# A change to a kernel

A Trainium2 kernel in raw Bass. Each change is traced through the code before it is run; then its result is given, and at the end why.

## The kernel

This version passes the check below. Parts that the changes do not touch are left out, as marked.

~~~python
from contextlib import ExitStack
import numpy as np
import concourse.bass as bass
import concourse.mybir as mybir
F32 = mybir.dt.float32
I32 = mybir.dt.int32
BF16 = mybir.dt.bfloat16
ALU = mybir.AluOpType
ACT = mybir.ActivationFunctionType
AX = mybir.AxisListType.X
ds = bass.ds
P = 128
N, D = 3125, 256
C = D // P
# ... lines 15 to 17 left out
NT = -(-N // P)
NP = NT * P
# ... lines 20 to 22 left out
EG = 4
BT = 2 * EG
NB = -(-E // (P * BT))
# ... lines 26 to 33 stand in the diff
KW = WN * ETY
NPASS = -(-N // (2 * WN))
ERAW = -(-ET // P)
UN, CG = 6, 3
# ... lines 38 to 43 stand in the diff
NCK = -(-NG // CG)
RW = 2 * WN
CR = CG * RW
HALF_AT = 5
H_OF = (2 * (HALF_AT + 1) * UN, NHG - 2 * (HALF_AT + 1) * UN)
H_AT = (0, H_OF[0])
HW = max(H_OF)
EARLY = 5
EARLY_AT = HALF_AT + 3
# ... lines 53 to 61 left out
EPS_LN, EPS_ATTN = 1e-5, 1e-6
# ... lines 63 to 69 left out
def build(nc, a, out):
    def scratch(name, shape, dt=F32):
        return nc.dram_tensor(name, shape, dt, kind="Internal").ap()
    kv_d = scratch("kv_scratch", (NP + NS * P, 2 * D))
# ... lines 74 to 79 stand in the diff
    x_d = a["x"]
    q_rows = q_d.rearrange("n (t d) -> (n t) d", d=D)
    with ExitStack() as ctx:
        def sb(name, shape, dt=F32):
            return ctx.enter_context(nc.sbuf_tensor(name, shape, dt))
        class Arena:
            def __init__(self, name, size):
                self.t, self.size, self.at = sb(name, [P, size]), size, 0
            def reset(self, at=0):
                self.at = at
            def take(self, *shape):
                n = int(np.prod(shape))
                v = self.t[:, self.at:self.at + n]
                self.at += n
                assert self.at <= self.size, self.at
                if len(shape) == 2:
                    return v.rearrange("p (a b) -> p a b", b=shape[1])
                if len(shape) == 3:
                    return v.rearrange("p (a b c) -> p a b c", b=shape[1], c=shape[2])
                if len(shape) == 4:
                    return v.rearrange("p (a b c d) -> p a b c d", b=shape[1], c=shape[2], d=shape[3])
                return v
        ident = sb("ident", [P, P])
        identb = sb("identb", [P, P], BF16)
# ... lines 104 to 109 stand in the diff
        wr = sb("wr", [P, D])
        br = sb("br", [P, 1])
        b1c = sb("b1c", [P, C])
# ... lines 113 to 118 left out
        nhalf = sb("nhalf", [P, NT])
# ... lines 120 to 134 left out
        tail_i = sb("tail_i", [P, 2], I32)
# ... lines 136 to 142 stand in the diff
        wall = big.take(NTY, C, 3 * D)
# ... lines 144 to 204 left out
# ... lines 205 to 219 stand in the diff
# ... lines 220 to 224 left out
        xr = edge.take(2, D)
        edge.reset()
        big.reset()
# ... lines 228 to 234 stand in the diff
        oneh = edge.take(RING, 2, P)
# ... lines 236 to 240 left out
# ... lines 241 to 246 stand in the diff
# ... lines 247 to 262 left out
# ... lines 263 to 268 stand in the diff
# ... lines 269 to 272 left out
        base_p = edge.take(2, 2)
        slot_p, in_p, tail_f = (edge.take(2) for _ in range(3))
# ... lines 275 to 280 stand in the diff
# ... lines 281 to 284 left out
# ... lines 285 to 292 stand in the diff
# ... lines 293 to 309 left out
        psum = ctx.enter_context(nc.psum_tensor("ps", [P, 8 * 512], F32))
        ps = [psum[:, i * 512:(i + 1) * 512] for i in range(8)]
        hslot = [psum[:, i * 1024:(i + 1) * 1024] for i in range(2)]
        stage_sems, stage_no, settled = [], [0], [None]
        def sem(name):
            stage_sems.append(nc.alloc_semaphore(name=f"s{stage_no[0]}_{name}"))
            return stage_sems[-1]
        def pair(name):
            return [sem(f"{name}0"), sem(f"{name}1")]
# ... lines 319 to 330 left out
            def at(self, d):
                j = self.k + d
                v = Tile(self.i + j // 2, j % 2, self.n)
                return None if isinstance(v.t, int) and not 0 <= v.t < self.n else v
# ... lines 335 to 337 left out
        def seen(eng, event, tile, unit=1):
            if tile is not None and isinstance(event, list):
                eng.wait_ge(event[tile.k], unit * (tile.i + 1))
            elif tile is not None:
                eng.wait_ge(event, tile.t + 1)
        def seen_all(eng, event, n, unit=1):
            seen(eng, event, Tile((n - 1) // 2, (n - 1) % 2, n), unit)
            seen(eng, event, Tile((n - 2) // 2, (n - 2) % 2, n), unit)
# ... lines 346 to 360 left out
        def at_least(eng, event, count):
            if count > 0:
                eng.wait_ge(event, count)
# ... lines 364 to 376 left out
        s_end, s_fresh = sem("tables_and_mix_stored"), sem("table_semaphores_cleared")
# ... lines 378 to 381 left out
        s_edges, s_types, s_x, s_w, s_wq, s_bd, s_vec = (sem(n) for n in (
# ... lines 383 to 390 left out
        s_var, s_rstd, s_pri = sem("variances"), sem("rstds"), sem("blocks_scaled")
# ... lines 392 to 397 left out
# ... lines 398 to 412 stand in the diff
        with nc.Block() as block:
            @block.sync
            def _(sp):
# ... lines 416 to 469 left out
                for t in range(ETY):
                    sp.dma_start(q_d[N:NP, t * D:(t + 1) * D], rows[LAST:P, NT - 1, :]).then_inc(s_padst, 16)
                def load_x(t):
# ... lines 473 to 476 left out
                    sp.dma_start(xr[0:n, t.k, :], x_d[t.t * P:t.t * P + n, :]).then_inc(m_xin[t.k], 16)
                def keep_mix(t):
# ... lines 479 to 484 stand in the diff
# ... lines 485 to 490 left out
# ... lines 491 to 496 stand in the diff
                seen_all(sp, g_qout, NS, 16)
                sp.sem_inc(s_end, 1)
            @block.gpsimd
            def _(pool):
# ... lines 501 to 504 left out
                pool.memset(rows[:, NT - 1, :], 0.0).then_inc(s_clear, 1)
# ... lines 506 to 575 left out
                def store_q(t):
                    if t is None:
                        return
# ... lines 579 to 608 stand in the diff
            def _(act):
# ... lines 610 to 675 left out
                act.wait_ge(s_vec, 16 * N_VEC)
                def centre(t):
                    if t is None:
# ... lines 679 to 685 stand in the diff
                    if t is None:
                        return
                    seen(act, m_q, t)
                    seen(act, m_exp, t.at(-2))
                    act.activation(qmin[:, t.k, :], ps[2][:, 0:D], ACT.Relu, scale=-1.0).then_inc(m_min, 1)
                    seen(act, m_kf, t.at(-2))
                    seen(act, m_min, t)
                    act.activation(qexp[:, t.k, :], qmin[:, t.k, :], ACT.Exp, scale=-1.0).then_inc(m_exp, 1)
                def affine(t):
# ... lines 695 to 721 stand in the diff
            def _(pe):
                pe.wait_ge(s_const, 1)
                pe.wait_ge(s_tyf, 1)
                pe.transpose(ps[7][:, 0:NT], typ_t[0:NT, :], ident[0:NT, 0:NT]).then_inc(s_tyT, 1)
# ... lines 726 to 853 left out
                def mix_q(t):
# ... lines 855 to 861 left out
                    ins.then_inc(m_q, 1)
                def mix_t(t):
# ... lines 864 to 867 left out
                    seen(pe, m_kf, t)
                    seen(pe, m_tx, t.at(-1))
                    for ch in range(C):
# ... lines 871 to 907 stand in the diff
# ... lines 908 to 910 left out
# ... lines 911 to 920 stand in the diff
# ... lines 921 to 1027 left out
                def scaled_blocks():
                    dve.wait_ge(s_bias, 16 * N_BIAS)
# ... lines 1030 to 1036 stand in the diff
                            r = slice(hf * HP, (hf + 1) * HP)
# ... lines 1038 to 1042 left out
                    dve.sem_inc(s_pri, 1)
# ... lines 1044 to 1130 left out
                cm = Chain(dve, vmx)
# ... lines 1132 to 1145 left out
                def attend(t):
# ... lines 1147 to 1157 left out
                                         ALU.mult))
# ... lines 1159 to 1194 stand in the diff
            got = [sem(f"rows_in{k}") for k in range(RING)]
# ... lines 1196 to 1201 left out
            mk, mxd, mT, mr, mB, sbt, exd, zz, ws = (sem(n) for n in (
                "marked", "maxima", "maxima_turned", "maxima_known", "maxima_spread", "subtracted", "exponentials",
# ... lines 1204 to 1210 stand in the diff
                "fb_v_in", "fb_messages", "fb_sums", "fb_added", "fb_row_index", "fb_step", "fb_step_2", "fb_step_3"))
# ... lines 1212 to 1223 left out
# ... lines 1224 to 1229 stand in the diff
                return eng.value_load(npass_i[0:1, 0:1], min_val=1, max_val=NPASS)
            @block.sync
            def _(sp):
# ... lines 1233 to 1238 left out
                def keys(b):
# ... lines 1240 to 1242 left out
                    at_least(sp, ab, 2 * (b - KRING) + 2)
                    rows_b = key_d[BT * b:BT * (b + 1), :].rearrange("(u h k) c -> h u (k c)", u=2, h=2)
# ... lines 1245 to 1250 stand in the diff
                q_window(1)
                keys(1)
                for b in range(1, NB):
# ... lines 1254 to 1261 stand in the diff
# ... lines 1262 to 1268 left out
            def _(pool):
# ... lines 1270 to 1298 left out
# ... lines 1299 to 1304 stand in the diff
# ... lines 1305 to 1323 left out
            def _(act):
# ... lines 1325 to 1365 left out
                def keep_sums(g):
# ... lines 1367 to 1369 left out
# ... lines 1370 to 1381 stand in the diff
# ... lines 1382 to 1413 left out
# ... lines 1414 to 1419 stand in the diff
                        act.wait_ge(fb_b, 16 * 2 * BT * (b + 1))
                        settle(act)
                        act.dma_start(v_d[ds(b, 1), :, :].rearrange("b p (k d) -> p (b k) d", d=D),
                                      kv[:, 0:2, :, :].rearrange("p s k d -> p (s k) d")[:, :, D:2 * D]).then_inc(fb_d, 16)
# ... lines 1424 to 1429 left out
            def _(pe):
# ... lines 1431 to 1474 left out
                def turn_maxima(b):
# ... lines 1476 to 1479 left out
                    pe.transpose(ps[1][:, 0:P], mx[:, b % 2, :], ident[:, :]).then_inc(mT, 1)
                def spread_maxima(b):
# ... lines 1482 to 1485 left out
                    pe.matmul(mB_ps, mall[0:TH, b:b + 1].to_broadcast([TH, P]), ident[0:TH, 0:TH],
                              start=True, stop=True).then_inc(mB, 1)
                def turn_bases(k):
# ... lines 1489 to 1497 stand in the diff
# ... lines 1498 to 1502 left out
# ... lines 1503 to 1511 stand in the diff
# ... lines 1512 to 1538 left out
# ... lines 1539 to 1544 stand in the diff
                    pe.matmul(mB_ps, fb_mT[0:TH, :].to_broadcast([TH, P]), ident[0:TH, 0:TH],
# ... lines 1546 to 1563 left out
            def _(dve):
# ... lines 1565 to 1604 left out
                def subtract(b):
# ... lines 1606 to 1642 left out
# ... lines 1643 to 1649 stand in the diff
                    chain(dve.tensor_tensor(slot_p[0:HW, :], base_p[0:HW, 1, :], base_p[0:HW, 0, :], ALU.subtract))
                    chain(dve.tensor_scalar(in_p[0:HW, :], slot_p[0:HW, :], 1.0, None, ALU.is_ge))
                    chain(dve.scalar_tensor_tensor(in_p[0:HW, :], slot_p[0:HW, :], float(WN), in_p[0:HW, :], ALU.is_lt,
# ... lines 1653 to 1684 left out
                def search(chain, step, k):
# ... lines 1686 to 1691 left out
                    elif step < 4 + NT:
# ... lines 1693 to 1698 stand in the diff
# ... lines 1699 to 1703 left out
                    subtract(b - 1)
# ... lines 1705 to 1712 stand in the diff
# ... lines 1713 to 1741 left out
# ... lines 1742 to 1747 stand in the diff
# ... lines 1748 to 1822 left out
# ... lines 1823 to 1837 stand in the diff
            ga_in, xn_in = ([sem(f"{n}{k}") for k in range(GR)] for n in ("agg_in", "xn_in"))
            ad, st3, v3, r3, g1, gs, st4, v4, r4, x3d, rwd, gt = (sem(n) for n in (
                "with_xn", "gnn_stats", "gnn_var", "gnn_rstd", "gained", "summed", "ffn_stats", "ffn_var", "ffn_rstd",
# ... lines 1841 to 1845 left out
            rows, cols = rows_c, cols_c
# ... lines 1847 to 1878 left out
            def _(sp):
                sp.wait_ge(s_fresh, 1)
                sp.wait_ge(s_zrow, 1)
                sp.wait_ge(ue, NG)
                def load_part(i):
# ... lines 1884 to 1890 stand in the diff
                    elif i < len(MIX_PARTS) + C + 2:
# ... lines 1892 to 1897 stand in the diff
                                 agg_d[at:at + H_OF[part] * WN, :].rearrange("(p s) d -> p s d", s=WN)[:, 0, :]
                                 ).then_inc(s_head[part], 16)
# ... lines 1900 to 1905 left out
# ... lines 1906 to 1911 stand in the diff
                    full = sum(1 for ck in range(ck0, chunks_through(k)) if chunk_groups(ck) == CG)
                    if full:
                        sp.dma_start(agg_d[W_AT + ck0 * CR:W_AT + (ck0 + full) * CR, :].rearrange("(c p) d -> p c d", p=CR),
                                     keep[0:CR, k % 2, 0:full, :]).then_inc(ck_st[k % 2], 16)
                    else:
                        n = chunk_groups(ck0) * RW
                        sp.dma_start(agg_d[W_AT + ck0 * CR:W_AT + ck0 * CR + n, :], keep[0:n, k % 2, 0, :]).then_inc(ck_st[k % 2], 16)
                    if k == HALF_AT + 1:
                        for i in range(2):
# ... lines 1921 to 1926 stand in the diff
                        store_totals(0, s_earlyst)
                        sp.wait_ge(sc_first, EARLY_AT)
                        sp.wait_ge(sc_second, EARLY_AT)
                        for t in range(GR):
                            load_xn(t)
                for i in range(2):
                    sp.wait_ge(ck_st[i], 16 * ((NU + 1 - i) // 2))
                load_heads(1)
# ... lines 1935 to 1942 left out
                for t in range(NT):
                    n = P if t < NT - 1 else LAST
                    sp.wait_ge(out_ok, t + 1)
                    sp.dma_start(out[t * P:t * P + n, :], rows[0:n, t, :]).then_inc(out_st, 16)
                sp.wait_ge(out_st, 16 * NT)
            @block.gpsimd
# ... lines 1949 to 1954 stand in the diff
                def load_tails(part):
                    pool.indirect_dma_start(tails[0:H_OF[part], part, :], None, agg_d[0:AR if part else W_HALF, :],
                                            bass.IndirectOffsetOnAxis(ap=tail_i[0:H_OF[part], part:part + 1], axis=0)
                                            ).then_inc(s_tails[part], 16)
# ... lines 1959 to 1977 left out
                def root(t, ready, mv, rs, done):
                    if not 0 <= t < NT:
                        return
                    pool.wait_ge(ready, t + 1)
                    pool.tensor_scalar(rs[:, t % 3, 1:2], mv[:, t % 3, 1:2], EPS_LN, None, ALU.add).then_inc(done, 1)
# ... lines 1983 to 1993 stand in the diff
                root(0, v4, mv4, rs4, r4)
                for i in range(2):
                    pool.wait_ge(ck_st[i], 16 * ((NU + 1 - i) // 2))
# ... lines 1997 to 2012 left out
            def _(act):
# ... lines 2014 to 2035 left out
                def gelu(p, q):
                    w = nodes_in(p)
                    at_least(act, y_in, period(p - 1)[0] if p else 0)
                    act.wait_ge(h_ps, p * NQ + q + 1)
                    for j in range(FS):
                        f = q * FS + j
                        ins = act.activation(fh[:, p % 2, f, 0:w], hslot[q % 2][:, j * GT * P:j * GT * P + w],
                                             ACT.Gelu_apprx_tanh, bias=fb1[:, f:f + 1])
                    ins.then_inc(hd, 1)
# ... lines 2045 to 2153 left out
            def _(dve):
# ... lines 2155 to 2167 left out
                def gnn_stats(i):
                    dve.wait_ge(ad, i + 1)
                    dve.bn_stats(sm3[:, i % 3, :], ga[:, i % GR, :]).then_inc(st3, 1)
                def gnn_var(i):
                    dve.wait_ge(st3, i + 1)
                    at_least(dve, r3, 2 * (i - 2))
                    dve.bn_aggr(mv3[:, i % 3, :], sm3[:, i % 3, :]).then_inc(v3, 1)
                def gained(i):
                    dve.wait_ge(v3, i + 1)
                    at_least(dve, rwd, i - 2)
# ... lines 2178 to 2183 stand in the diff
                                             ALU.add).then_inc(gs, 1)
                def ffn_stats(i):
                    dve.wait_ge(gs, i + 1)
                    dve.bn_stats(sm4[:, i % 3, :], gb[:, i % 3, :]).then_inc(st4, 1)
                def ffn_var(i):
                    dve.wait_ge(st4, i + 1)
                    at_least(dve, r4, 2 * (i - 2))
                    dve.bn_aggr(mv4[:, i % 3, :], sm4[:, i % 3, :]).then_inc(v4, 1)
# ... lines 2192 to 2242 left out
                for k in range(NU):
# ... lines 2244 to 2247 left out
                    scale(dve, k, 1).then_inc(sc_second, 1)
# ... lines 2249 to 2255 stand in the diff
                    normalise_pair(i)
# ... lines 2257 to 2359 left out
~~~

## The check

Each version is built for the chip and then run in the instruction-level simulator with its race detector on. The run must end, and the outputs must be finite and agree with the reference within bounds. A version can fail by a data race, a semaphore race, a deadlock, NaN or inf, wrong values, a read of memory that it has not written, or a refusal by the build. The simulator fills memory that was never written with NaN and refuses most reads of bytes that still belong to an earlier tile.

## Change 1, to the kernel above

~~~diff
--- before.py
+++ after.py
@@ -26,8 +26,8 @@
 ET = NB * BT
 NG = ET // EG
 NHG = 2 * NG
-RING = 7
-RING_BIG = RING - 1
+RING = 6
+RING_BIG = RING
 QRING = 4
 KRING = 2
 WN = 21
@@ -38,6 +38,7 @@
 MIX_PARTS = [(t, min(2, NT - t)) for t in range(0, NT, 2)]
 HP = P // 2
 SEARCH_AT = 6
+MIX_FROM = [2 + 3 * m // 2 for m in range(NT)]
 SEARCH_STEPS = 4 + NT + 4
 SELECT_STEPS = 1 + C + 1 + 4
 NU = -(-NG // UN)
@@ -74,6 +75,8 @@
     q_d = scratch("q_scratch", (NP + NS * P, ETY * D))
     xn_d = scratch("xn_scratch", (NP, D))
     mix_d = scratch("mix_scratch", (NP, D))
+    x1_d = scratch("mix_x1_scratch", (NT, P, D))
+    x2_d = scratch("mix_x2_scratch", (NP, D))
     agg_d = scratch("agg_scratch", (AR, D))
     v_d = scratch("edge_v_scratch", (NB, P, BT * D))
     key_d = scratch("key_scratch", (ET, P), BF16)
@@ -104,6 +107,8 @@
         ones = sb("ones", [P, P])
         wmix = sb("wmix", [P, 4 * C * D])
         wqT, w1T, w2T = (wmix[:, i * C * D:(i + 1) * C * D].rearrange("p (c o) -> p c o", c=C) for i in range(3))
+        x1e = wmix[:, 0:2 * D].rearrange("p (k d) -> p k d", d=D)
+        x2e = wmix[:, 3 * C * D:3 * C * D + 2 * D].rearrange("p (k d) -> p k d", d=D)
         vec_names = ["L0_gnn_ln_g", "L0_gnn_ln_b", "L0_mix_ln2_g", "L0_mix_ln2_b", "L0_mix_b2", "L0_ffn_b2",
                      "L0_mix_ln1_g", "L0_mix_ln1_b"]
         vecs = {n: sb("v_" + n, [P, D]) for n in vec_names}
@@ -136,7 +141,7 @@
         node_i3 = sb("node_i3", [P, NT], I32)
         step_f = sb("step_f", [P, NHG])
         big = Arena("big", NG * C * 2 * KW + RING_BIG * EG * 2 * D)
-        edge = Arena("edge", 7808)
+        edge = Arena("edge", 7992)
         rows_1 = big.take(NT, D + 1)
         rows = rows_1[:, :, 0:D]
         cols = big.take(C, NP)
@@ -205,15 +210,12 @@
         tx = big.take(2, D)
         xh = big.take(2, D)
         x1T = big.take(3, D)
-        hT = big.take(2, D)
         assert big.at <= rel_end
         big.reset(xs_at)
-        x2m = big.take(2, D)
         mo = big.take(2, D)
         den = big.take(2, H)
-        sts, mvs, rss = big.take(4, 6), big.take(4, 2), big.take(4, 2)
+        sts, mvs, rss = big.take(2, 6), big.take(2, 2), big.take(2, 2)
         nmr = big.take(2)
-        x1g = big.take(3, D)
         assert big.at <= mix_end
         tab_at = edge.at
         lane_of = edge.take(NT, P // 2).rearrange("p a b -> p (a b)").bitcast(BF16).rearrange("p (t m) -> p t m", m=P)
@@ -228,7 +230,7 @@
         ustore = big.take(NG, C, 2 * KW)
         kv_at = big.at
         kv = big.take(RING_BIG, EG, 2 * D)
-        kv_slots = [kv[:, s, :, :] for s in range(RING_BIG)] + [wmix[:, :].rearrange("p (k d) -> p k d", k=EG)]
+        kv_slots = [kv[:, s, :, :] for s in range(RING_BIG)]
         keyr = edge.take(KRING, P * 2).rearrange("p a b -> p (a b)").bitcast(BF16).rearrange("p (b u j) -> p b u j", u=2, j=2 * P)
         ohT = edge.take(2, 2 * P)
         dist = edge.take(2 * P)
@@ -241,6 +243,10 @@
         neg_key = edge.take(ET)
         iota_m, iota_mi = edge.take(64), edge.take(64).bitcast(I32)
         gap = edge.take(4, 64)
+        base_f = edge.take(NHG + 1)
+        hTe = edge.take(D)
+        x2s = edge.take(6)
+        assert edge.at <= NT * D + 32
         edge.reset()
         big.reset()
         fb_s = big.take(ET, H)
@@ -263,6 +269,7 @@
         fb_v = big.take(BT, D)
         fb_oh = big.take(BT, KW + 1)
         rows_c = edge.take(NT, D)
+        edge.take(32)
         selT = edge.take(C, ETY, P)
         sel96 = edge.take(TH)
         mneg = edge.take(1)
@@ -275,6 +282,7 @@
         node_f, last_f, cnt_f, is_head, no_row = (edge.take(NT) for _ in range(5))
         last_i, cnt_i = (edge.take(NT).bitcast(I32) for _ in range(2))
         junk = edge.take(NHG)
+        same_last = edge.take(NHG)
         edge.reset()
         big.reset(kv_at)
         fw1 = big.take(C, F)
@@ -285,8 +293,9 @@
         FSP_FREE = max(g for g in range(NG) if g % RING == (big.at - 1 - kv_at) // (EG * 2 * D)) + 1
         zrow = big.take(D)
         same_h = [vecs[name][0:HW, 0:NHG] for name in ("L0_mix_ln1_g", "L0_mix_ln1_b")]
-        same_t = [vecs[name][0:HW, 0:NHG] for name in ("L0_mix_ln2_g", "L0_mix_ln2_b")]
-        base_f = vecs["L0_mix_b2"][:, 0:NHG + 1]
+        x2v = vecs["L0_mix_ln1_g"][:, NHG:NHG + 2 * NT].rearrange("p (t k) -> p t k", k=2)
+        x2r = vecs["L0_mix_ln1_b"][:, NHG:NHG + NT]
+        same_t = [vecs["L0_mix_ln2_b"][0:HW, 0:NHG], same_last[0:HW, :]]
         heads, tails, total = wqT, w1T, w2T
         big.reset()
         cols_c = big.take(C, NP)
@@ -398,15 +407,15 @@
         g_T, g_Tc, g_w, g_kv, g_kvc, g_q, g_qc, g_qp, g_qpc = (
             sem(n) for n in ("g_T", "g_Tc", "g_weights", "g_kv", "g_kvc", "g_q", "g_qc", "g_qp", "g_qpc"))
         m_st = pair("mix_stored")
-        m_q, m_min, m_exp, m_kf, m_t, m_tx, m_r1, m_rs, m_xh, m_T, m_x1, m_h, m_g, m_y, m_c, m_r2, m_out = (
+        m_q, m_min, m_exp, m_kf, m_t, m_tx, m_r1, m_rs, m_xh, m_T, m_x1, m_out = (
             sem(n) for n in ("mix_q", "mix_min", "mix_exp", "mix_kf", "mix_t", "mix_tx", "mix_rstd_1", "mix_shift", "mix_xh",
-                             "mix_turned", "mix_x1", "mix_h", "mix_gelu", "mix_y", "mix_stats_2", "mix_rstd_2", "mix_out"))
+                             "mix_turned", "mix_x1", "mix_x_added"))
+        m_x1st = pair("mix_x1_stored")
         m_xin = pair("mix_x_in")
-        vmx, pmx, m_xg = sem("mix_step"), sem("mix_pool_step"), sem("mix_x1_gained")
+        vmx, pmx = sem("mix_step"), sem("mix_pool_step")
         N_VEC = 5
         mix_vecs = ["L0_mix_b2", "L0_mix_ln2_g", "L0_mix_ln2_b", "L0_gnn_ln_b"]
-        mix_vecs += [name for name in vec_names if name in ("L0_mix_ln1_g", "L0_mix_ln1_b")]
-        late_vecs = [name for name in vec_names if name not in mix_vecs]
+        late_vecs = [name for name in vec_names if name not in mix_vecs + ["L0_mix_ln1_g", "L0_mix_ln1_b"]]
         N_BIAS, N_LATE = 2 * NTY + len(mix_vecs) + 1, len(late_vecs) + 3
         PARTS, BY_DVE = (0, 5, 10, 15, NT), 10
         N_ROWS = 2 + len(vec_names) + 2
@@ -479,6 +488,8 @@
                     load_x(t.at(1))
                     seen(sp, m_out, t)
                     sp.dma_start(mix_d[t.t * P:(t.t + 1) * P, :], mo[:, t.k, :]).then_inc(m_st[t.k], 16)
+                    seen(sp, m_x1, t)
+                    sp.dma_start(x1_d[t.t, :, :], x1T[:, t.t % 3, :]).then_inc(m_x1st[t.k], 16)
                     if t.t == 2:
                         for name in late_vecs:
                             sp.dma_start(vecs[name][:, :], a[name].rearrange("(r d) -> r d", r=1).to_broadcast([P, D])
@@ -491,6 +502,7 @@
                 load_x(Tile(0, 0, NT))
                 flat(NT, keep_mix)
                 seen_all(sp, m_st, NT, 16)
+                seen_all(sp, m_x1st, NT, 16)
                 sp.wait_ge(s_late, 16 * N_LATE)
                 sp.wait_ge(s_padst, 16 * (ETY + ERAW))
                 sp.sem_inc(s_end, 1)
@@ -579,30 +591,20 @@
                     seen(pool, g_qpc, t)
                     pool.indirect_dma_start(q_d[:, :], where(t), tab_q[:, t.k, :], None).then_inc(g_qout[t.k], 16)
                 cm = Chain(pool, pmx)
-                def roots(t, ready, done, n):
+                def roots(t, ready, done):
                     if t is None:
                         return
                     seen(pool, ready, t)
-                    j = 2 * n + t.k
+                    j = t.k
                     cm(pool.tensor_scalar(rss[:, j, 1:2], mvs[:, j, 1:2], EPS_LN, None, ALU.add))
                     pool.tensor_tensor(rss[:, j, 0:1], rss[:, j, 1:2], nhalf[:, 0:1], ALU.pow).then_inc(done, 1)
-                def gained(t):
-                    if t is None:
-                        return
-                    if t.t == 0:
-                        pool.wait_ge(s_pri, 1)
-                    seen(pool, m_xh, t)
-                    seen(pool, m_c, t.at(-3))
-                    pool.tensor_tensor(x1g[:, t.t % 3, :], xh[:, t.k, :], vecs["L0_mix_ln1_g"][:, :], ALU.mult).then_inc(m_xg, 1)
                 load(Tile(0, 0, NS))
                 load(Tile(0, 1, NS))
                 for s in range(NS + 1):
                     t, m = Tile(s // 2, s % 2, NS), Tile(s // 2, s % 2, NT)
-                    roots(m.at(-5), m_c, m_r2, 1)
-                    gained(m.at(-2))
                     load(t.at(2))
                     store_kv(t.at(0))
-                    roots(m.at(-1), m_tx, m_r1, 0)
+                    roots(m.at(-1), m_tx, m_r1)
                     store_q(t.at(-1))
                 seen_all(pool, g_kvout, NS, 16)
             @block.scalar
@@ -679,7 +681,6 @@
                         return
                     seen(act, m_rs, t)
                     seen(act, m_T, t.at(-2))
-                    seen(act, m_xg, t.at(-2))
                     act.activation(xh[:, t.k, :], tx[:, t.k, :], ACT.Identity, bias=nmr[:, t.k:t.k + 1],
                                    scale=rss[:, t.k, 0:1]).then_inc(m_xh, 1)
                 def elu(t):
@@ -695,27 +696,17 @@
                     if t is None:
                         return
                     seen(act, m_T, t)
-                    seen(act, m_y, t.at(-3))
+                    seen(act, m_x1st, t.at(-3), 16)
                     for ch in range(C):
                         ins = act.activation(x1T[:, t.t % 3, ch * P:(ch + 1) * P], ps[6][:, ch * P:(ch + 1) * P], ACT.Identity,
                                              bias=ln1b[:, ch:ch + 1], scale=ln1g[:, ch:ch + 1])
                     ins.then_inc(m_x1, 1)
-                def gelu(t):
-                    if t is None:
-                        return
-                    seen(act, m_h, t)
-                    seen(act, m_y, t.at(-2))
-                    for j in range(C):
-                        ins = act.activation(hT[:, t.k, j * P:(j + 1) * P], ps[7][:, j * P:(j + 1) * P], ACT.Gelu,
-                                             bias=b1c[:, j:j + 1])
-                    ins.then_inc(m_g, 1)
                 for s in range(NS + 1):
                     t, m = Tile(s // 2, s % 2, NS), Tile(s // 2, s % 2, NT)
                     centre(m.at(-2))
                     elu(m.at(0))
                     affine(m.at(-2))
                     weights(t.at(1))
-                    gelu(m.at(-3))
                     turn_in(t.at(1))
                     q_out(t.at(-1))
             @block.tensor
@@ -871,37 +862,14 @@
                         ins = pe.matmul(ps[5][:, ch * 132:(ch + 1) * 132], qf[:, t.k, ch * P:(ch + 1) * P], kvd[:, ch, :],
                                         start=True, stop=True)
                     ins.then_inc(m_t, 1)
-                def mix_h(t):
-                    if t is None:
-                        return
-                    if t.t == 0:
-                        pe.wait_ge(s_vec, 16 * N_VEC)
-                    seen(pe, m_x1, t)
-                    seen(pe, m_g, t.at(-1))
-                    for o in range(C):
-                        for ch in range(C):
-                            ins = pe.matmul(ps[7][:, o * P:(o + 1) * P], w1T[:, ch, o * P:(o + 1) * P],
-                                            x1T[:, t.t % 3, ch * P:(ch + 1) * P], start=(ch == 0), stop=(ch == C - 1))
-                    ins.then_inc(m_h, 1)
                 def mix_turn(t):
                     if t is None:
                         return
                     seen(pe, m_xh, t)
                     seen(pe, m_x1, t.at(-1))
-                    seen(pe, m_c, t.at(-3))
                     for ch in range(C):
                         ins = pe.transpose(ps[6][:, ch * P:(ch + 1) * P], xh[:, t.k, ch * P:(ch + 1) * P], ident[:, :])
                     ins.then_inc(m_T, 1)
-                def mix_y(t):
-                    if t is None:
-                        return
-                    seen(pe, m_g, t)
-                    seen(pe, m_x1, t.at(2))
-                    seen(pe, m_c, t.at(-1))
-                    y_ps = ps[6][:, 0:D]
-                    pe.matmul(y_ps, hT[:, t.k, 0:P], w2T[:, 0, :], start=True, stop=False)
-                    ins = pe.matmul(y_ps, hT[:, t.k, P:2 * P], w2T[:, 1, :], start=False, stop=True)
-                    ins.then_inc(m_y, 1)
                 for s in range(NS + 1):
                     t, m = Tile(s // 2, s % 2, NS), Tile(s // 2, s % 2, NT)
                     mix_q(m.at(0))
@@ -911,10 +879,8 @@
                     mix_t(m.at(-1))
                     mix_turn(m.at(-2))
                     queries(t.at(0))
-                    mix_h(m.at(-3))
                     turn_in(t.at(1))
                     by_type(t.at(-1))
-                    mix_y(m.at(-4))
             @block.vector
             def _(dve):
                 c = Chain(dve, vc)
@@ -1030,7 +996,6 @@
                     dve.wait_ge(s_bd, 16 * (P // DK) * 2)
                     c(dve.tensor_tensor(vecs["L0_mix_ln2_b"][:, :], vecs["L0_mix_ln2_b"][:, :], vecs["L0_gnn_ln_b"][:, :],
                                         ALU.add))
-                    c(dve.tensor_tensor(vecs["L0_mix_b2"][:, :], vecs["L0_mix_b2"][:, :], vecs["L0_mix_ln1_b"][:, :], ALU.add))
                     c(dve.tensor_scalar(pri[:, :], pri[:, :], float(1.0 / np.sqrt(DK).astype(np.float32)), None, ALU.mult))
                     for ch in (1, 0):
                         for hf in range(2):
@@ -1159,36 +1124,19 @@
                     cm(dve.tensor_tensor(tx[:, t.k, :], tx[:, t.k, :], rows[:, t.t, :], ALU.add))
                     cm(dve.bn_stats(sts[:, t.k, :], tx[:, t.k, :]))
                     dve.bn_aggr(mvs[:, t.k, :], sts[:, t.k, :]).then_inc(m_tx, 1)
-                def residual(t):
+                def with_x(t):
                     if t is None:
                         return
-                    seen(dve, m_y, t)
-                    seen(dve, m_out, t.at(-2))
-                    seen(dve, m_xg, t)
-                    cm(dve.tensor_tensor(x2m[:, t.k, :], ps[6][:, 0:D], x1g[:, t.t % 3, :], ALU.add))
-                    cm(dve.tensor_tensor(x2m[:, t.k, :], x2m[:, t.k, :], vecs["L0_mix_b2"][:, :], ALU.add))
-                    cm(dve.bn_stats(sts[:, 2 + t.k, :], x2m[:, t.k, :]))
-                    dve.bn_aggr(mvs[:, 2 + t.k, :], sts[:, 2 + t.k, :]).then_inc(m_c, 1)
-                def finish(t):
-                    if t is None:
-                        return
-                    seen(dve, m_c, t)
-                    cm(dve.scalar_tensor_tensor(x2m[:, t.k, :], x2m[:, t.k, :], mvs[:, 2 + t.k, 0:1], vecs["L0_mix_ln2_g"][:, :],
-                                                ALU.subtract, ALU.mult))
                     seen(dve, m_xin, t, 16)
-                    cm(dve.tensor_tensor(xr[:, t.k, :], xr[:, t.k, :], vecs["L0_mix_ln2_b"][:, :], ALU.add))
-                    seen(dve, m_r2, t)
                     seen(dve, m_st, t.at(-2), 16)
-                    dve.scalar_tensor_tensor(mo[:, t.k, :], x2m[:, t.k, :], rss[:, 2 + t.k, 0:1], xr[:, t.k, :],
-                                             ALU.mult, ALU.add).then_inc(m_out, 1)
+                    dve.tensor_tensor(mo[:, t.k, :], xr[:, t.k, :], vecs["L0_mix_ln2_b"][:, :], ALU.add).then_inc(m_out, 1)
                 for s in range(NS + 1):
                     t, m = Tile(s // 2, s % 2, NS), Tile(s // 2, s % 2, NT)
-                    residual(m.at(-5))
                     ty = kv_out(t.at(0))
                     elu(m.at(0))
                     q_bias_in(t.at(0), ty)
                     attend(m.at(-1))
-                    finish(m.at(-5))
+                    with_x(m.at(-2))
                     shift(m.at(-1))
             table_sems = stage_sems[first_of_tables:]
             settled[0] = sem("settled_edges")
@@ -1204,7 +1152,14 @@
                 "totals", "weights"))
             s_ed, s_zk = sem("edge_consts"), sem("totals_kept")
             s_baseT = sem("bases_turned")
+            x1in, x2st = pair("x1_in"), pair("x2_stored")
+            hp, hk, yp, yr, ya, yv = (sem(n) for n in (
+                "mix_h_ps", "mix_h_gelu", "mix_y_ps", "mix_y_row", "mix_y_stats", "mix_y_var"))
             vd, pd = sem("edge_step"), sem("edge_pool_step")
+            assert [s.num for s in table_sems] == list(range(table_sems[0].num, table_sems[-1].num + 1))
+            for s in table_sems:
+                nc.release_semaphore(s)
+            stage_no[0] += 1
             fb_a, fb_b, fb_c, fb_d, fb_e, fb_f1, fb_g = (sem(n) for n in (
                 "fb_index", "fb_rows", "fb_scores", "fb_v_kept", "fb_maxima", "fb_spread", "fb_totals"))
             fb_h, fb_i, fb_j, fb_k, fb_l, fb_v1, fb_v2, fb_v3 = (sem(n) for n in (
@@ -1224,6 +1179,9 @@
             wgt = ps[3][:, 2 * BT * H:4 * BT * H].rearrange("p (u k) -> p u k", u=2)
             qr_ps = [psum[:, (4 + 2 * u) * 512:(6 + 2 * u) * 512] for u in range(2)]
             fac_ps = [ps[7][:, 0:ETY * NB], ps[0][:, 0:ETY * NB]]
+            h_ps_e, y_ps_e = ps[0][:, 0:D], ps[0][:, D:2 * D]
+            def mix_tiles(b, lag):
+                return [m for m in range(NT) if MIX_FROM[m] + lag == b]
             def in_range(g):
                 return 0 <= g < NG
             def passes_of(eng):
@@ -1245,6 +1203,12 @@
                     for hg in range(2):
                         sp.dma_start(keyr[64 * hg:64 * hg + 64, s, :, :], rows_b[hg:hg + 1, :, :].to_broadcast([64, 2, 2 * P])
                                      ).then_inc(kin[s], 16)
+                def load_x1(m):
+                    at_least(sp, yp, m - 1)
+                    sp.dma_start(x1e[:, m % 2, :], x1_d[m, :, :]).then_inc(x1in[m % 2], 16)
+                def store_x2(m):
+                    sp.wait_ge(yr, m + 1)
+                    sp.dma_start(x2_d[m * P:(m + 1) * P, :], x2e[:, m % 2, :]).then_inc(x2st[m % 2], 16)
                 sp.wait_ge(s_end, 2)
                 keys(0)
                 q_window(0)
@@ -1254,8 +1218,13 @@
                     keys(b + 1)
                     q_window(2 * b)
                     q_window(2 * b + 1)
+                    for m in mix_tiles(b, 2):
+                        load_x1(m)
+                    for m in mix_tiles(b, 4):
+                        store_x2(m)
                 n = passes_of(sp)
                 with sp.If(n > 1):
+                    sp.wait_ge(s_fresh, 1)
                     sp.wait_ge(fb_d, 16 * (NB + 1))
                     sp.wait_ge(fb_p, 1)
                     with sp.Fori(0, NPASS) as r:
@@ -1299,6 +1268,7 @@
                 assert c.n == SELECT_STEPS
                 n = passes_of(pool)
                 with pool.If(n > 1):
+                    pool.wait_ge(s_fresh, 1)
                     pool.wait_ge(fb_a, 1)
                     pool.iota(base_i[:, :], pattern=[[WN, NHG]], base=0, channel_multiplier=0)
                     pool.iota(fb_acc.bitcast(I32).rearrange("p a b -> p (a b)")[:, 0:KW + 1], pattern=[[1, KW + 1]], base=0,
@@ -1370,12 +1340,21 @@
                     act.activation(ustore[:, g, :, :].rearrange("p c (g k) -> p c g k", g=2),
                                    sums_of(g).rearrange("p (c g k) -> p c g k", c=C, g=2)[:, :, :, 0:KW], ACT.Copy
                                    ).then_inc(ue, 1)
+                def mix_gelu(m):
+                    act.wait_ge(hp, m + 1)
+                    at_least(act, yp, m)
+                    for j in range(C):
+                        ins = act.activation(hTe[:, j * P:(j + 1) * P], h_ps_e[:, j * P:(j + 1) * P], ACT.Gelu,
+                                             bias=b1c[:, j:j + 1])
+                    ins.then_inc(hk, 1)
                 act.wait_ge(s_end, 2)
                 distances(0)
                 for b in range(-1, NB - 1):
                     keep_sums(2 * b - 4)
                     if b >= 0:
                         distances(2 * b + 2)
+                    for m in mix_tiles(b, 1):
+                        mix_gelu(m)
                     keep_rows(2 * b - 3)
                     exponentials(b - 1)
                     onehots(2 * b)
@@ -1414,6 +1393,7 @@
                 keep_sums(NG - 1)
                 n = passes_of(act)
                 with act.If(n > 1):
+                    act.wait_ge(s_fresh, 1)
                     act.wait_ge(s_zk, 1)
                     act.sem_inc(fb_d, 16)
                     with act.Fori(0, NB) as b:
@@ -1489,9 +1469,26 @@
                     pe.wait_ge(s_ed, 1 + k)
                     for part in range(2):
                         for o in range(2):
-                            ins = pe.matmul(ps[0][0:HW, 2 * o + part:2 * o + part + 1],
+                            ins = pe.matmul(ps[1][0:HW, 216 + 2 * o + part:217 + 2 * o + part],
                                             base_f[0:1, H_AT[part] + o:H_AT[part] + o + HW], ones[0:1, 0:1], start=True, stop=True)
                     ins.then_inc(s_baseT, 1)
+                def mix_h(m):
+                    pe.wait_ge(x1in[m % 2], 16 * (m // 2 + 1))
+                    at_least(pe, yr, m)
+                    for o in range(C):
+                        for ch in range(C):
+                            ins = pe.matmul(h_ps_e[:, o * P:(o + 1) * P], w1T[:, ch, o * P:(o + 1) * P],
+                                            x1e[:, m % 2, ch * P:(ch + 1) * P], start=(ch == 0), stop=(ch == C - 1))
+                    ins.then_inc(hp, 1)
+                def mix_y(m):
+                    pe.wait_ge(hk, m + 1)
+                    for ch in range(C):
+                        pe.matmul(y_ps_e, hTe[:, ch * P:(ch + 1) * P], w2T[:, ch, :], start=(ch == 0), stop=False)
+                    for ch in range(C):
+                        ins = pe.matmul(y_ps_e[:, ch * P:(ch + 1) * P], x1e[:, m % 2, ch * P:(ch + 1) * P], ident[:, :],
+                                        start=False, stop=(ch == C - 1))
+                    ins.then_inc(yp, 1)
+                pe.wait_ge(s_vec, 16 * N_VEC)
                 pe.wait_ge(s_end, 2)
                 pe.wait_ge(s_ed, 1)
                 for b in range(-1, NB - 1):
@@ -1503,9 +1500,13 @@
                     window_sums(2 * b - 3)
                     spread_maxima(b - 1)
                     turn_sums(2 * b - 3)
+                    for m in mix_tiles(b, 1):
+                        mix_y(m)
                     totals(b - 1)
                     target_rows(2 * b + 2)
                     window_sums(2 * b - 2)
+                    for m in mix_tiles(b, 0):
+                        mix_h(m)
                 target_rows(NG - 1)
                 turn_sums(NG - 6)
                 turn_maxima(NB - 2)
@@ -1539,6 +1540,7 @@
                 turn_sums(NG - 1)
                 n = passes_of(pe)
                 with pe.If(n > 1):
+                    pe.wait_ge(s_fresh, 1)
                     pe.wait_ge(fb_e, 1)
                     pe.transpose(ps[1][:, 0:P], mx[:, 0, :], ident[:, :]).then_inc(fb_e, 1)
                     pe.wait_ge(fb_e, 3)
@@ -1643,7 +1645,7 @@
                 def shared_nodes(chain, part, k):
                     if part == 0:
                         dve.wait_ge(s_baseT, k)
-                        chain(dve.tensor_copy(base_p[0:HW, :, :], ps[0][0:HW, 0:4].rearrange("p (o a) -> p o a", o=2)))
+                        chain(dve.tensor_copy(base_p[0:HW, :, :], ps[1][0:HW, 216:220].rearrange("p (o a) -> p o a", o=2)))
                     dve.tensor_scalar(same_h[part], base_f[0:HW, 0:NHG], base_p[0:HW, 0, part:part + 1], None, ALU.is_equal)
                     dve.tensor_scalar(same_t[part], base_f[0:HW, 0:NHG], base_p[0:HW, 1, part:part + 1], None, ALU.is_equal)
                 def tail_rows(chain):
@@ -1693,6 +1695,16 @@
                         last_base(chain, step - 4)
                     elif step < SEARCH_STEPS:
                         node_rows(chain, step - 4 - NT)
+                def mix_row(m):
+                    dve.wait_ge(yp, m + 1)
+                    at_least(dve, x2st[m % 2], 16 * (m // 2))
+                    dve.tensor_tensor(x2e[:, m % 2, :], y_ps_e, vecs["L0_mix_b2"][:, :], ALU.add).then_inc(yr, 1)
+                def mix_stats(m):
+                    dve.wait_ge(yr, m + 1)
+                    dve.bn_stats(x2s, x2e[:, m % 2, :]).then_inc(ya, 1)
+                def mix_var(m):
+                    dve.wait_ge(ya, m + 1)
+                    dve.bn_aggr(x2v[:, m, :], x2s).then_inc(yv, 1)
                 first_index(c)
                 float_bases(c)
                 for b in range(NB - 1):
@@ -1705,8 +1717,14 @@
                     head_sums(2 * b + 1)
                     weights(b - 1)
                     mark(b)
+                    for m in mix_tiles(b, 1):
+                        mix_row(m)
                     messages(2 * b - 2)
+                    for m in mix_tiles(b, 1):
+                        mix_stats(m)
                     messages(2 * b - 1)
+                    for m in mix_tiles(b, 1):
+                        mix_var(m)
                     if b >= SEARCH_AT:
                         search(c, b - SEARCH_AT, 1)
                 products(NG - 2)
@@ -1742,6 +1760,7 @@
                 factors(c, 1)
                 n = passes_of(dve)
                 with dve.If(n > 1):
+                    dve.wait_ge(s_fresh, 1)
                     dve.wait_ge(s_zk, 1 + C)
                     dve.wait_ge(ue, NG)
                     c1, c2, cw = Chain(dve, fb_v1), Chain(dve, fb_v2), Chain(dve, fb_f2)
@@ -1823,15 +1842,13 @@
                     negate_maximum(c1)
                     factors(c1, 2)
                     dve.wait_ge(s_zk, 1 + 2 * C)
-            assert [s.num for s in table_sems] == list(range(table_sems[0].num, table_sems[-1].num + 1))
-            for s in table_sems:
-                nc.release_semaphore(s)
-            stage_no[0] += 1
             vc, pc = sem("vector_step"), sem("pool_step")
             s_zrow, s_zst = sem("zero_row"), sem("zero_row_stored")
             sc_first, sc_second, ck_ps, ck_kept = (sem(n) for n in (
                 "scaled_first", "scaled_second", "rows_ps", "rows_kept"))
-            ck_st, mix_in = pair("rows_stored"), sem("mix_in")
+            ck_st, mix_in = pair("rows_stored"), [sem(f"x_rows_in{j}") for j in range(3)]
+            x2in, x2g, rp = pair("x2_in"), sem("x2_gained"), sem("rows_prepared")
+            s_x2r = sem("x2_rstds")
             s_fw, s_head, s_tails = sem("ffn_weights_in"), pair("heads_in"), pair("tails_in")
             s_total, s_totalk, s_totalst = pair("totals_ps"), pair("totals_kept"), sem("totals_stored")
             s_earlyst = sem("early_totals_stored")
@@ -1884,7 +1901,7 @@
                     if i < len(MIX_PARTS):
                         t, n = MIX_PARTS[i]
                         sp.dma_start(rows[:, t:t + n, :], mix_d[t * P:(t + n) * P, :].rearrange("(t p) d -> p t d", p=P)
-                                     ).then_inc(mix_in, 16)
+                                     ).then_inc(mix_in[i % 3], 16)
                     elif i < len(MIX_PARTS) + C:
                         ch = i - len(MIX_PARTS)
                         sp.dma_start(fw1[:, ch, :], a["L0_ffn_w1"][ch * P:(ch + 1) * P, :]).then_inc(s_fw, 16)
@@ -1892,6 +1909,11 @@
                         j = (i - len(MIX_PARTS) - C) * FS
                         sp.dma_start(fw2[:, j:j + FS, :], a["L0_ffn_w2"][j * P:(j + FS) * P, :].rearrange("(j p) d -> p j d", p=P)
                                      ).then_inc(s_fw, 16)
+                def load_x2(t):
+                    if t >= NT:
+                        return
+                    at_least(sp, rp, t - 1)
+                    sp.dma_start(x2e[:, t % 2, :], x2_d[t * P:(t + 1) * P, :]).then_inc(x2in[t % 2], 16)
                 def load_heads(part):
                     at = W_AT + H_AT[part] * WN
                     sp.dma_start(heads[0:H_OF[part], part, :],
@@ -1906,6 +1928,10 @@
                 sp.dma_start(agg_d[P:W_AT, :], zrow[0:W_AT - P, :]).then_inc(s_zst, 16)
                 load_part(0)
                 load_part(1)
+                for i in range(2):
+                    sp.wait_ge(x2st[i], 16 * ((NT + 1 - i) // 2))
+                load_x2(0)
+                load_x2(1)
                 for k in range(NU):
                     sp.wait_ge(ck_kept, chunks_through(k))
                     ck0 = k * (UN // CG)
@@ -1921,6 +1947,8 @@
                             sp.wait_ge(ck_st[i], 16 * ((HALF_AT + 2 - i) // 2))
                         load_heads(0)
                     load_part(k + 2)
+                    load_x2(2 * k + 2)
+                    load_x2(2 * k + 3)
                     if k == EARLY_AT:
                         sp.wait_ge(s_zst, 32)
                         sp.wait_ge(s_totalk[0], 1)
@@ -1949,6 +1977,22 @@
             def _(pool):
                 c = Chain(pool, pc)
                 pool.wait_ge(s_fresh, 1)
+                def prepare_row(t):
+                    if t >= NT:
+                        return
+                    pool.wait_ge(x2in[t % 2], 16 * (t // 2 + 1))
+                    x2 = x2e[:, t % 2, :]
+                    pool.tensor_tensor(x2, x2, vecs["L0_mix_ln2_g"][:, :], ALU.mult).then_inc(x2g, 1)
+                    pool.wait_ge(mix_in[t // 2 % 3], 16 * (t // 6 + 1))
+                    pool.wait_ge(x2g, t + 1)
+                    pool.tensor_tensor(rows[:, t, :], x2, rows[:, t, :], ALU.add).then_inc(rp, 1)
+                pool.wait_ge(yv, NT)
+                pool.tensor_scalar(x2v[:, :, 1], x2v[:, :, 1], EPS_LN, None, ALU.add).then_inc(s_x2r, 1)
+                pool.wait_ge(s_x2r, 1)
+                pool.tensor_tensor(x2r, x2v[:, :, 1], nhalf[:, :], ALU.pow).then_inc(s_x2r, 1)
+                pool.wait_ge(s_x2r, 2)
+                for t in range(2 * (HALF_AT + 1)):
+                    prepare_row(t)
                 pool.wait_ge(s_zst, 32)
                 for i in range(2):
                     pool.wait_ge(ck_st[i], 16 * ((HALF_AT + 2 - i) // 2))
@@ -1983,11 +2027,15 @@
                     pool.wait_ge(done, 2 * t + 1)
                     pool.tensor_tensor(rs[:, t % 3, 0:1], rs[:, t % 3, 1:2], nhalf[:, 0:1], ALU.pow).then_inc(done, 1)
                 load_tails(0)
+                for t in range(2 * (HALF_AT + 1), 2 * EARLY_AT):
+                    prepare_row(t)
                 pool.wait_ge(sc_first, EARLY_AT)
                 pool.wait_ge(sc_second, EARLY_AT)
                 pool.wait_ge(s_earlyst, 16)
                 for t in range(EARLY):
                     gather(t)
+                for t in range(2 * EARLY_AT, NT):
+                    prepare_row(t)
                 root(0, v3, mv3, rs3, r3)
                 root(1, v3, mv3, rs3, r3)
                 root(2, v3, mv3, rs3, r3)
@@ -2178,6 +2226,7 @@
                     dve.scalar_tensor_tensor(gb[:, i % 3, :], ga[:, i % GR, :], mv3[:, i % 3, 0:1], vecs["L0_gnn_ln_g"][:, :],
                                              ALU.subtract, ALU.mult).then_inc(g1, 1)
                 def with_rows(i):
+                    dve.wait_ge(rp, i + 1)
                     dve.wait_ge(r3, 2 * i + 2)
                     dve.wait_ge(g1, i + 1)
                     dve.scalar_tensor_tensor(gb[:, i % 3, :], gb[:, i % 3, :], rs3[:, i % 3, 0:1], rows[:, i, :], ALU.mult,
@@ -2249,7 +2298,6 @@
                     if k in STATS_AT:
                         stats_of(k - STATS_AT[0])
                         gained(k - STATS_AT[0])
-                dve.wait_ge(mix_in, 16 * len(MIX_PARTS))
                 first_three()
                 n = 0
                 for i in range(3, NT, 2):
~~~

### Trace

1. Hunks in order.
- RING 7→6, RING_BIG 6: `kv`, `oneh`. `MIX_FROM` added.
- DRAM `x1_d`, `x2_d`. Views `x1e` = wmix[0:512], `x2e` = wmix[1536:2048].
- Arena `edge` 7808→7992. `hT`, `x2m`, `x1g` go and `sts/mvs/rss` halve. The kv slot on wmix goes. `base_f`, `hTe`, `x2s`, a 32-column gap and `same_last` move or appear; `x2v`, `x2r` go into vecs.
- Table stage: semaphores for h, gelu, y, stats go; `m_x1st` pair arrives. SP stores x1T; pool loses `gained`; ACT loses `gelu`; PE loses `mix_h/mix_y`; DVE `residual/finish` becomes `with_x`.
- Edge stage: `x1in`, `x2st`, `hp, hk, yp, yr, ya, yv`; PSUM bank 0 holds h and y; `turn_bases` moves to bank 1 columns 216:220. `s_fresh` waits enter the fallback branches; table semaphores are released earlier.
- Last stage: `mix_in` becomes three semaphores; `x2in`, `x2g`, `rp`, `s_x2r`; SP `load_x2`, pool `prepare_row`, DVE waits `rp`.

2. Space. NT = 25. `oneh` shrinks by 7·256 − 6·256 = 256 columns. `base_f` (NHG+1), `hTe` 256 and `x2s` 6 are added. E is not printed, so no total can be formed; the new assert bounds the edge items at 25·256+32 = 6432, exactly where `selT` starts after `rows_c` and the 32-column gap. The x2v slice needs NHG+50 ≤ 256, which cannot be confirmed without E.

3. wmix sharing. Does loading x1e destroy live weights? Columns 0:512 are `wqT`, read by the table stage. SP loads after `sp.wait_ge(s_end, 2)`, and SP's own part of s_end follows all x1 stores, each behind `m_x1`. `w1T`, `w2T` occupy 512:1536, which neither x1e nor x2e touches. That closes it.

4. x1e ring. `load_x1(m)` waits yp ≥ m−1, and `mix_y(m-2)` raises yp to m−1 after the last read of that slot. For m=2: yp ≥ 1, tile 0 done. For m=24: yp ≥ 23. PE waits x1in[0] ≥ 208 for m=24, the thirteenth load. Counts agree.

5. Bank 0. Can PE write while DVE or ACT reads? `mix_h(m)` waits yr ≥ m, so DVE has finished y of m−1. `mix_y(m)` waits hk ≥ m+1, so ACT has finished h. `mix_row(m)` waits yp ≥ m+1. The Trainium skill says a collision is per bank and quadrant, and these waits serialize all three engines. The y group starts with one start=True matmul over all 256 columns at ch=0; the two identity matmuls then add x1, channels contracted, giving nodes by channels as x2e needs. The other users of bank 0 and bank 1 are partly in omitted lines.

6. Edge-stage waiting. For m=1, MIX_FROM=3. In PE's trip 3, `mix_y(0)` needs hk 1, which ACT gives early in trip 3; `mix_h(1)` at the end of the trip needs yr 1 from DVE's trip 3, after target rows and totals have been issued. SP loads tile 1 in its trip 5, two trips ahead. The printed order shows no cycle here. x2e: `mix_row(m)` waits x2st for m−2, stored in SP's trip MIX_FROM[m]+1. `mix_stats` overwrites the single `x2s` after `mix_var` of the previous tile without an explicit yv wait; the Trainium skill speaks of same-engine read-after-write, not of this direction.

7. Table-stage x1T store. x1T has three slots, `m_x1st` two semaphores. Does `seen(act, m_x1st, t.at(-3), 16)` identify one store? For t=5 it awaits tile 2: m_x1st[0] ≥ 32. Tile 4 also increments m_x1st[0], and SP issues it after `seen(sp, m_x1, t)` for tile 4, that is before affine(5). affine(4) waited only for tile 1, on the other semaphore. No wait on `m_x1st` makes store 2 complete before store 4 starts, and the Trainium skill warns that engine completions of two DMAs sharing a semaphore can fill a count. This is a semaphore-race exposure unless something else orders the two stores. In contrast `with_x` waits m_st for t−2 before store t can be issued, which is sound.

8. Last stage, mix_in. Part i and part i+3 share a semaphore. Part k+2 is issued in trip k, after trip k−1's `load_x2(2k+1)` demanded rp ≥ 2k, so part k−1 has been consumed. That separation holds.

9. Last stage, x2 loads against pool order. SP's `load_x2(t)` waits rp ≥ t−1. HALF_AT=5 and EARLY_AT=8. Pool prepares rows 0..11, waits for ck_st, runs `load_tails(0)`, prepares rows 12..15, then executes
`pool.wait_ge(s_earlyst, 16)` before `for t in range(2 * EARLY_AT, NT)`.
So rp stops at 16 until s_earlyst arrives.
- k=0: loads 2, 3 need rp 1, 2.
- k=5: loads 12, 13 need rp 11, 12; the first batch supplies 12.
- k=6: loads 14, 15 need 13, 14. SP has issued stores 0..5, which is what pool's ck_st wait asks, so pool reaches rows 12..15.
- k=7: loads 16, 17 need 15, 16; still met.
- k=8: load 18 needs rp ≥ 17, meaning row 16 prepared.

10. Who produces s_earlyst? In SP's trip k, the order is `load_part(k + 2)`, `load_x2(2 * k + 2)`, `load_x2(2 * k + 3)`, and only then `if k == EARLY_AT:` with `store_totals(0, s_earlyst)`. At k=8 SP stands in load_x2(18) for rp ≥ 17 before it can issue that store. Pool stands at s_earlyst ≥ 16 before it can prepare row 16. Could the guard `if t >= NT` skip it? 18 < 25, so no. Could another call feed s_earlyst? The printed call under EARLY_AT is the one issuing it, and trip 8 must exist for that. Each engine waits for the other on every schedule.

11. Remaining checks. `x2v[:, :, 1]`, `x2r` and `nhalf` are all [P, 25]; pool operands lie in SBUF. DVE's `rp` wait precedes its read of rows; DVE would stall with the others.

12. Weighing. The m_x1st sharing in step 7 comes earlier in the run but depends on two stores overlapping or on how strictly the detector treats it. The cycle in steps 9 and 10 needs no timing: rp is stuck at 16, SP wants 17, and s_earlyst is issued behind that wait. The forecast is a hang in the last stage, with a semaphore race as the second candidate.

Verdict before the run: it deadlocks (chance of passing: 4 in 100).

### Result

The version failed with a data race.

~~~text
PsumBankConflict: PSUM bank conflict (core 0): DVE READ(ps) and the earlier PE WRITE(ps) both use PSUM bank 1, partitions 0-31, and nothing orders them: the earlier instruction is PE instruction #932 and engine DVE is only synchronized with PE instructions through #930.
Prior Instruction I-13003 :  PE Matmult out=[dt.float32@ps_set+677:[[4096, 96], [1, 1]]] in=[dt.float32@ones_set:[[128, 128], [1, 1]], dt.float32@edge_set+4560:[[7992, 128], [1, 96]]] start_tensor_calc=False stop_tensor_calc=True tile_size=(128, 128) tile_position=(0, 0)  update:S[s1_totals]++1
Current Instruction I-15424 : DVE TensorCopy wait:S[s1_bases_turned]>=1 out=[dt.float32@edge_set+7374:[[7992, 124], [1, 4]]] in=[dt.float32@ps_set+728:[[4096, 124], [1, 4]]]  update:S[s1_edge_step]++1
~~~

## Trying a fix

PE's totals matmul #932 writes bank 1 (677 - 512 = column 165); DVE's copy reads columns 216:220 (728 - 512). `turn_bases` moving into that bank set this off. DVE knows PE only through #930, likely the end of `mix_y`; `s_baseT` does not cover `totals(b-1)`, issued later in the trip. Separate columns do not help: collisions go by bank and quadrant.

The copy needs a window without PE writes to bank 1. Before `subtract(b-1)`, a wait on `mB` covers the spread, and `totals(b-1)` likely follows through subtraction and exponentials. A `zz` wait at the old place would leave the next `turn_maxima` open; bank 0 is full.

Step 10's cycle also stands: SP awaits `rp` 17 before storing `s_earlyst`, so those loads move behind the store.

~~~diff
--- before.py
+++ after.py
@@ -1643,8 +1643,10 @@
                     chain(dve.tensor_copy(tail_f, tail_i[:, :]))
                     chain(dve.tensor_copy(node_f, node_i3[:, :]))
+                def keep_bases(chain, k):
+                    dve.wait_ge(s_baseT, k)
+                    chain(dve.tensor_copy(base_p[0:HW, :, :], ps[1][0:HW, 216:220].rearrange("p (o a) -> p o a", o=2)))
                 def shared_nodes(chain, part, k):
-                    if part == 0:
-                        dve.wait_ge(s_baseT, k)
-                        chain(dve.tensor_copy(base_p[0:HW, :, :], ps[1][0:HW, 216:220].rearrange("p (o a) -> p o a", o=2)))
+                    if part == 0 and k > 1:
+                        keep_bases(chain, k)
                     dve.tensor_scalar(same_h[part], base_f[0:HW, 0:NHG], base_p[0:HW, 0, part:part + 1], None, ALU.is_equal)
                     dve.tensor_scalar(same_t[part], base_f[0:HW, 0:NHG], base_p[0:HW, 1, part:part + 1], None, ALU.is_equal)
@@ -1714,4 +1716,7 @@
                     maximum(b - 1)
                     products(2 * b + 1)
+                    if b == SEARCH_AT:
+                        dve.wait_ge(mB, b)
+                        keep_bases(c, 1)
                     subtract(b - 1)
                     head_sums(2 * b + 1)
@@ -1948,6 +1953,4 @@
                         load_heads(0)
                     load_part(k + 2)
-                    load_x2(2 * k + 2)
-                    load_x2(2 * k + 3)
                     if k == EARLY_AT:
                         sp.wait_ge(s_zst, 32)
@@ -1958,4 +1961,6 @@
                         for t in range(GR):
                             load_xn(t)
+                    load_x2(2 * k + 2)
+                    load_x2(2 * k + 3)
                 for i in range(2):
                     sp.wait_ge(ck_st[i], 16 * ((NU + 1 - i) // 2))
~~~

At trip 6, `mB` 6 follows `spread_maxima(5)`, and the copy finishes before `subtract(5)` lets PE reach the next totals, so bank 1 should be quiet. In the last stage `s_earlyst` no longer waits for row 16. The risks are the left-out call of `turn_bases(1)`, which must precede that spread, a left-out bank 1 write after it, and faults in the last stage, which this run never reached. Chance of passing: 57 in 100.

The patched version passed the check.

The run confirms the two moves together: bank 1's conflict is cured and the last stage ends; neither move ran alone, nor was the version run on a chip. It gives up only the later place of DVE's copy: by step 10's count, loads 18 and 19 could not be issued in their old place. The window rests on left-out lines. The claim that a `zz` wait "would leave the next `turn_maxima` open" is probably wrong: DVE calls `maxima(b)` in trip b+1, after trip b's search, and `turn_maxima(b)` appears to transpose its result, though the wait between them is left out. The fallback's copy for `k > 1` keeps only the `s_baseT` wait; its PE order deserves a look.

## Why change 1 failed

The rule goes by bank and 32-partition quadrant. Before the change the bases lay in `ps[0][0:HW, 0:4]`, outside bank 1's traffic.

For the second fault: an engine must not wait for progress that depends on a transfer it issues only after that wait.

On a chip, accesses overlapping in time would raise `PSUM_COLLISION` and can return wrong data; that is not run.

The trace in hindsight. Step 5 stopped short, and so step 12's forecast of a hang missed the fault that came first. Step 1 listed that "`turn_bases` moves to bank 1 columns 216:220", but step 5 examined only h and y in bank 0 and left with "The other users of bank 0 and bank 1 are partly in omitted lines." Bank 1 was never traced, though printed `turn_maxima` writes `ps[1][:, 0:P]` and the search that reads the bases starts only at `if b >= SEARCH_AT`.

The cycle of steps 9 and 10 recounts, but it lies in a later stage, which the failing run never reached. The patched version moves the loads behind the store and ran to its end; the loads in their old place were not run with the first fault gone.

Step 7's `m_x1st` sharing is untouched, and neither run reported it. That does not settle it for a chip.

To carry over. When a small PSUM result moves to another bank, list every engine's access to that bank, in the quadrants the result uses, that may run beside its write or its read. Disjoint columns and a wait for the producer do not order the other engine's later writes.
